# A change to a kernel

A Trainium2 kernel in raw Bass. Each change is traced through the code before it is run; then its result is given, and at the end why.

## The inputs

From the reference program:

~~~python
kernel_name = 'mk_early_fusion_embed_d2_tok_img768_r4_f64e65'
~~~

The reference program's inputs, by name, type and shape:

~~~text
x: float32 [8, 2, 128, 128]
x_txt: int32 [8, 128]
mask_BS_i2_0: int32 [8, 128]
L0_tok_proj_w: float32 [192, 512]
L0_tok_proj_b: float32 [192]
L0_tok_pos_emb: float32 [1, 64, 192]
L0_txt_token_table: float32 [8000, 192]
L0_txt_segm_table: float32 [3, 192]
L0_attn_W_biv: float32 [192, 192]
L0_attn_b_biv: float32 [192]
L0_attn_W_decay: float32 [1, 192]
L0_attn_b_decay: float32 [1]
L0_attn_W_in: float32 [192, 192]
L0_attn_b_in: float32 [192]
L0_ffn_router_w: float32 [192, 8]
L0_ffn_router_b: float32 [8]
L0_ffn_w1: float32 [8, 192, 288]
L0_ffn_b1: float32 [8, 288]
L0_ffn_w2: float32 [8, 288, 192]
L0_ffn_b2: float32 [8, 192]
L1_attn_qkv_w: float32 [576, 192]
L1_attn_proj_w: float32 [192, 192]
L1_attn_proj_b: float32 [192]
L1_ffn_ln_gamma: float32 [192]
L1_ffn_ln_beta: float32 [192]
L1_ffn_router_w: float32 [192, 8]
L1_ffn_w1: float32 [8, 192, 768]
L1_ffn_w2: float32 [8, 768, 192]
~~~

## The kernel

This version passes the check below. Parts that the changes do not touch are left out, as marked.

~~~python
from contextlib import ExitStack
import numpy as np
import concourse.bass as bass
from concourse import mybir
F32 = mybir.dt.float32
BF16 = mybir.dt.bfloat16
I32 = mybir.dt.int32
U32 = mybir.dt.uint32
ALU = mybir.AluOpType
ACT = mybir.ActivationFunctionType
AX = mybir.AxisListType.X
P = 128
B, NPATCH, NTXT, D = 8, 64, 128, 192
T = NPATCH + NTXT
NTOK = B * T
NJ = NTOK // P
NPJ = B * NPATCH // P
KC = 96
NK = D // KC
PD = 512
VOCAB, NSEG = 8000, 3
NB = D // 3
NCH = 4
# ... lines 24 to 34 left out
EPS = 1e-5
TCH = 64
NCHUNK = T // TCH
PBLK = (8,) * 7
# ... lines 39 to 50 stand in the diff
C_TOK = C_RST + NE * NJ
C_PAD = C_TOK + NA
C_PADQ = C_PAD + 1
C_EPS, C_HPI, C_PART, C_MAGIC = C_PADQ + 32, C_PADQ + 33, C_PADQ + 34, C_PADQ + 35
# ... lines 55 to 61 stand in the diff
WQ = 3 * D + NE + 1
DL = D + NE
def build(nc, x, out):
    ctx = ExitStack()
    with ctx:
        def sb(name, shape, dt=F32):
            return ctx.enter_context(nc.sbuf_tensor(name, shape, dt))
        def sem(name):
            return ctx.enter_context(nc.semaphore(name))
# ... lines 71 to 80 left out
        ybuf = nc.dram_tensor("expert_rows", [TOPK * NTOK + 32 * P, D], F32, kind="Internal").ap()
        con = sb("con", [P, NCONST])
# ... lines 83 to 88 stand in the diff
        a1 = sb("a1", [P, NJ, D])
        xT = sb("xT", [P, NK, NTOK])
        st = sb("st", [P, NJ, 6])
# ... lines 92 to 95 left out
        ids = sb("ids", [P, B], I32)
        ids2 = sb("ids2", [P, B], I32)
        segt = sb("segt", [NSEG, D])
        wst = sb("wst", [KC + 1, NK, 4, P])
# ... lines 100 to 149 left out
        Mt = mraw.rearrange("p (t a r c) -> p t a r c", a=NCH, r=3, c=4)
        Mf = mraw.rearrange("p (t a e) -> p e a t", a=NCH, e=12)
        hist = carve(reg1, (T + 1) * NCH * 4).rearrange("p (a c t) -> p t a c", a=NCH, c=4)
        biv = carve(reg1, 3 * NCH * T).rearrange("p (c a t) -> p c a t", c=3, a=NCH)
        dec = carve(reg1, NCH * T).rearrange("p (a t) -> p a t", a=NCH)
        U = NCH * TCH
# ... lines 156 to 169 left out
        negI = carve(reg1, P)
        halfI = carve(reg1, P)
# ... lines 172 to 180 left out
        reg3 = sb("reg3", [P, max(2 * HID1 + RING * D2, 13 * U)])
        setB = Buffers(reg3[:, 0:13 * U], a1f[:, 0:9 * U])
        sets = (setA, setB, setA)
# ... lines 184 to 197 left out
        lab = carve(reg1, B * NTXT)[0:NSEG, :].bitcast(I32)
        lab2 = carve(reg1, B * NTXT)[0:NSEG, :].bitcast(I32)
# ... lines 200 to 205 stand in the diff
        prn = carve(reg1, NK * D)[0:KC, :].rearrange("p (k n) -> p k n", k=NK)
        assert o <= NR1
        w1r = xT[:, :, :].rearrange("p k t -> p (k t)")[:, 0:2 * W1R].rearrange("p (b f) -> p b f", b=2)
# ... lines 209 to 229 left out
        attT = reg3[0:KC + 1, 0:NK * NTOK].rearrange("p (g t) -> p g t", g=NK)
        att = a1
        o = 0
        hact2 = carve(reg3, HID1).rearrange("p (b f) -> p b f", b=2)
        hTs = carve(reg3, HID1).rearrange("p (b f) -> p b f", b=2)
        hT2 = reg3[:, 0:2 * HID1].rearrange("p (b f) -> p b f", b=2)
        xs = carve(reg3, RING * D2).rearrange("p (s n) -> p s n", s=RING)
        ys = a1[:, 0:YRING, :]
# ... lines 238 to 251 stand in the diff
        ring_ready = sem("ring_ready"); hist_copied = sem("hist_copied")
        term_ready = sem("term_ready"); pair_mm = sem("pair_mm"); pair_ready = sem("pair_ready")
# ... lines 254 to 256 left out
        xt_psum = sem("xt_psum"); xT_ready = sem("xT_ready")
        h_ready = sem("h_ready")
        proj_mm = sem("proj_mm"); ev_act = sem("ev_act"); ev_dve = sem("ev_dve")
        sq_ready = sem("sq_ready"); th2_ready = sem("th2_ready"); th_ready = sem("th_ready")
        rk_ready = sem("rk_ready"); turns_ready = sem("turns_ready"); y_ready = sem("y_ready")
        trig_ready = sem("trig_ready"); seg_ev = sem("seg_ev")
        m_ready = sem("m_ready"); cs_ready = sem("cs_ready"); w2_ready = sem("w2_ready"); rd_ready = sem("rd_ready"); neg_ready = sem("neg_ready"); twice_ready = sem("twice_ready")
        q0_ready = sem("q0_ready"); v_ready = sem("v_ready"); vv_ready = sem("vv_ready"); qk_ready = sem("qk_ready")
        sqv_ready = sem("sqv_ready"); asm_mm = sem("asm_mm"); sin_ready = sem("sin_ready"); ld_idw = sem("ld_idw"); base_ready = sem("base_ready"); off_ev = sem("off_ev"); diag_ev = sem("diag_ev"); ev_biv = sem("ev_biv")
# ... lines 266 to 287 left out
        NPAIR = NJ // 2
        NBP = B // 2
        SLOTS = 32
        NGRP = T // SLOTS
        ring = [bank[2 + b][:, :].rearrange("p (t a c) -> p t a c", a=NCH, c=4) for b in range(2)]
# ... lines 293 to 295 left out
        LG_BANK = 6
        X_BANKS = (0, 2)
# ... lines 298 to 304 stand in the diff
            return [i, NPJ + 2 * i, NPJ + 2 * i + 1]
        GROUPS = {1: [list(range(4 * g, 4 * g + 4)) for g in range(3)],
# ... lines 307 to 320 left out
        def tok_rows(dram, first=0):
            return dram[first:first + NTOK, :].rearrange("(j p) n -> p j n", p=P)
        b3 = [P, 3, NCH, TCH]
        def chunk(v, c):
            return v[..., c * TCH:(c + 1) * TCH]
        def dec2(c, n):
            return chunk(dec, c).unsqueeze(1).to_broadcast([P, n, NCH, TCH])
        def entries(c, sl):
            return Mf[:, sl, :, c * TCH:(c + 1) * TCH]
        def theta2(ns, eng, link, c):
            S = sets[c]
            eng.wait_ge(sq_ready, c + 1)
# ... lines 333 to 339 stand in the diff
            nc.scalar.activation(S.th[:, 1], S.th[:, 0], ACT.Sqrt, scale=0.25).then_inc(th_ready, 1)
            if c:
                act.wait_ge(twice_ready, 1)
                nc.scalar.activation(S.rd[:, 0], chunk(dec, c), ACT.Sqrt).then_inc(rd_ready, 1)
        def turns_of(act, link, c):
            S = sets[c]
            act.wait_ge(th_ready, c + 1)
            link(nc.scalar.activation(S.yy[:, 0], S.th[:, 1], ACT.Identity, bias=con[:, C_MAGIC:C_MAGIC + 1],
                                      scale=float(1.0 / np.pi)))
            link(nc.scalar.activation(S.yy[:, 0], S.yy[:, 0], ACT.Identity, bias=con[:, C_MAGIC + 1:C_MAGIC + 2]))
            nc.scalar.activation(S.nn[:, 0], S.yy[:, 0], ACT.Copy, scale=-C1)
            nc.scalar.activation(S.nn[:, 1], S.yy[:, 0], ACT.Copy, scale=-C2).then_inc(turns_ready, 1)
        def trig_of(act, link, c):
# ... lines 353 to 356 left out
            nc.scalar.activation(S.trig[:, 2], S.trig[:, 1], ACT.Sin, bias=con[:, C_HPI:C_HPI + 1],
                                 scale=-1.0).then_inc(trig_ready, 1)
# ... lines 359 to 368 left out
        def load_acc(eng, p):
            wait_scatters(eng, 0)
            buf = (xn, a1)[p]
            rows = tok_rows(ybuf, p * NTOK)
            for g, ab in enumerate(ACC):
                js = slice(*ab)
                eng.dma_start(buf[:, js, :], rows[:, js, :]).then_inc(acc_ld[g], 16)
        @block.sync
        def _(sp):
            sp.dma_start(projT, x["projT"].rearrange("(k p) n -> p k n", p=P)).then_inc(ld_patch, 16)
            for q in range(2):
# ... lines 380 to 389 stand in the diff
                sp.dma_start(rw1[0:KC, k, :], x["rw1"][rows, :]).then_inc(ld_rt, 16)
                sp.dma_start(prw[0:KC, k, 0:D], x["prT"][rows, :]).then_inc(ld_attn, 16)
# ... lines 392 to 407 left out
            for g in range(3):
                js = slice(4 * g, 4 * g + 4)
                sp.wait_ge(xn_ready, NJ + 4 * g + 4)
                sp.dma_start(tok_rows(xd[0])[:, js, :], xn[:, js, :]).then_inc(xd_written, 16)
# ... lines 412 to 425 left out
            sp.dma_start(tok_rows(xd[1][:, 0:D]), xn[:, :, :]).then_inc(xd_written, 16)
            sp.dma_start(tok_rows(xd[1][:, D:DX]), xn[:, :, 0:DX - D]).then_inc(xd_written, 16)
# ... lines 428 to 431 left out
            sp.wait_ge(stored, 16)
            wait_scatters(sp, 1)
# ... lines 434 to 439 stand in the diff
            for b in range(B):
                pool.indirect_dma_start(xn[:, NPJ + b, :], None, x["table"],
                                        bass.IndirectOffsetOnAxis(ap=ids2[:, b:b + 1], axis=0)
                                        ).then_inc(gath[b // 2], 16)
            G = nc.gpsimd
            def angle_left(c):
                S = sets[c]
# ... lines 447 to 449 left out
            def quaternion(c):
# ... lines 451 to 453 left out
                G.tensor_tensor(S.fq[:, 1], S.trig[:, 2], S.rd[:, 0], ALU.mult).then_inc(q0_ready, 1)
                link(G.tensor_tensor(S.fq[:, 0], S.trig[:, 0], S.rd[:, 0], ALU.mult))
                pool.wait_ge(rk_ready, c + 1)
                link(G.tensor_tensor(S.fq[:, 0], S.fq[:, 0], S.rk[:, 0], ALU.mult))
                G.tensor_tensor(S.v, chunk(biv, c), S.fq[:, 0:1].to_broadcast(b3), ALU.mult).then_inc(v_ready, 1)
                pool.wait_ge(v_ready, c)
                G.tensor_tensor(S.vv[:, 0:2], S.v[:, 0:2], S.v[:, 1:3], ALU.mult)
                G.tensor_tensor(S.vv[:, 2], S.v[:, 2], S.v[:, 0], ALU.mult).then_inc(vv_ready, 1)
# ... lines 462 to 468 stand in the diff
            angle_left(1)
            quaternion(1)
# ... lines 471 to 483 left out
            for b, n in enumerate(PBLK):
                i0 = PAIR0 + 2 * sum(PBLK[:b])
# ... lines 486 to 492 stand in the diff
                    for r in range(3):
                        ins = nc.gpsimd.tensor_tensor(term[b % 2][k][:, 0:n, :, r, :],
                                                      second[:, :, :, r, k:k + 1].to_broadcast([P, n, NCH, 4]),
                                                      first[:, :, :, k, :], ALU.mult)
                    ins.then_inc(term_ready, 1)
            for first, end in zip(ODD, ODD[1:]):
                n, i0, i1 = end - first, PAIR0 + 2 * first, PAIR0 + 2 * end
# ... lines 500 to 506 left out
            def route_share(l):
                G = nc.gpsimd
                pool.wait_ge(slot_ready, l + 1)
                for a in range(NAACT, NAP[l]):
                    G.tensor_scalar(oneA[:, a, :], iotab[:, :], slf[:, 2, a:a + 1], None,
                                    ALU.is_equal).then_inc(oneP_ready, 1)
            def expert_dma(l):
# ... lines 514 to 537 left out
                ahead = RING + (3, 2)[l]
# ... lines 539 to 564 left out
            route_share(1)
            expert_dma(1)
# ... lines 567 to 579 stand in the diff
                m = ln_sem(n, g)
                js = ln_cols(n, g)
                act.wait_ge(var_ready, m)
                if n == 4:
                    nc.scalar.activation(sd2[:, 1, js], mv[:, js, 1], ACT.Sqrt, bias=con[:, C_EPS2:C_EPS2 + 1],
                                         scale=1.0 + EPS)
                nc.scalar.activation(sd2[:, 0, js] if n == 4 else std[:, js], mv[:, js, 1], ACT.Sqrt,
                                     bias=con[:, C_EPS:C_EPS + 1]).then_inc(std_ready, 1)
            def ln_norm(n, g, src):
                act.wait_ge(rstd_ready, ln_sem(n, g))
                if n == 2 and g == 0:
                    for i in range(4):
                        last = nc.scalar.activation(nmr[:, i:i + 1], mv[:, i, 0:1], ACT.Identity, scale=rstd[:, i:i + 1])
                    link(last)
                    link(nc.scalar.activation(nmr[:, 0:4], nmr[:, 0:4], ACT.Copy, scale=-1.0))
                for j, i in zip(GROUPS[n][g], range(NJ)[ln_cols(n, g)]):
                    nc.scalar.activation(xn[:, j, :], src[:, j, :], ACT.Identity,
# ... lines 597 to 638 stand in the diff
                nc.scalar.activation(xT[0:KC, :, col:col + 256],
                                     bank[q % 2][0:KC, :].rearrange("p (k t) -> p k t", k=NK),
                                     ACT.Copy).then_inc(xT_ready, 1)
            def norm5(i):
                act.wait_ge(rstd_ready, ln_sem(4, i))
                for n, j in enumerate(trio(i)):
# ... lines 645 to 682 stand in the diff
            nc.scalar.activation(rsum[:, :, :], bank[0][:, n:n + 2 * NE].rearrange("p (v e) -> p v e", v=2),
                                 ACT.Copy).then_inc(rsum_ready, 1)
            def squares_q0(c):
                act.wait_ge(q0_ready, c)
                nc.scalar.activation(sets[c].cs[:, 0], sets[c].fq[:, 1], ACT.Square).then_inc(cs_ready, 1)
            def squares_v(c):
                act.wait_ge(v_ready, c)
                nc.scalar.activation(sets[c].sq, sets[c].v, ACT.Square).then_inc(sqv_ready, 1)
            def keep_diagonal(c):
# ... lines 692 to 694 left out
                nc.scalar.activation(entries(c, slice(10, 11)),
                                     bank[7][:, 0:U].rearrange("p (e a t) -> p e a t", e=1, a=NCH),
                                     ACT.Copy).then_inc(diag_ev, 1)
            def keep_pairs(b):
                act.wait_ge(pair_mm, b + 1)
                nc.scalar.activation(comp[b].rearrange("p i a r c -> p (i a r c)"), bank[PAIR_BANK[b]][:, 0:48 * PBLK[b]],
                                     ACT.Copy).then_inc(pair_ready, 1)
            def keep_off(c):
                for r, (bk, sl) in enumerate(((5, slice(1, 5, 3)), (6, slice(6, 10, 3)), (4, slice(2, 9, 6)))):
# ... lines 704 to 706 left out
                    nc.scalar.activation(entries(c, sl), bank[bk][:, :].rearrange("p (e a t) -> p e a t", e=2, a=NCH),
                                         ACT.Copy).then_inc(off_ev, 1)
# ... lines 709 to 711 left out
            def keep_states(g):
# ... lines 713 to 717 left out
                if g + 1 < NGRP:
                    nc.scalar.activation(hist[:, SLOTS * g + 1:end + 1].rearrange(along),
                                         ring[g % 2].rearrange(along), ACT.Copy).then_inc(hist_copied, 1)
                else:
                    act.wait_ge(odd_mult, 1)
                    nc.scalar.activation(hist[:, SLOTS * g + 2:end + 1:2].rearrange(along),
                                         ring[g % 2][:, 1:SLOTS:2].rearrange(along), ACT.Copy).then_inc(hist_copied, 1)
# ... lines 725 to 750 left out
            def route_share(l):
                act.wait_ge(slot_ready, l + 1)
                for half in range(2):
                    a0, a1_ = half * NAACT // 2, (half + 1) * NAACT // 2
                    for a in range(a0, a1_):
                        last = nc.scalar.activation(oneA[:, a, :], iotab[:, :], ACT.Abs, bias=slf[:, 2, a:a + 1],
                                                    scale=-1.0)
                    link(last)
                    nc.scalar.activation(oneA[:, a0:a1_, :], oneA[:, a0:a1_, :], ACT.Relu,
                                         bias=con[:, C_ONE:C_ONE + 1], scale=-1.0).then_inc(oneS_ready, 1)
            def experts(l, func, hid):
# ... lines 762 to 776 left out
                def copy_w2(i, p, e):
                    if i >= 2:
                        act.wait_ge(g2_mm, l * NT + i - 1)
                    nc.scalar.activation(w2r[:, p, :],
                                         w2b.rearrange("p e c n -> p (e c n)")[:, bass.ds(e * W2R, W2R)],
                                         ACT.Copy).then_inc(w2r_act, 1)
# ... lines 783 to 799 left out
            for ch in range(NCH):
                act.wait_ge(back_mm, 3 + ch)
                nc.scalar.activation(h[:, NPJ + ch:NPJ + ch + 5:4, :].rearrange("p a (n c) -> p a c n", c=3),
                                     bank[TB[ch]][:, 0:3 * LW].rearrange("p (c w) -> p c w", c=3)[:, :, 0:P].rearrange(
                                         "p c (a n) -> p a c n", a=2), ACT.Copy).then_inc(h_added, 1)
# ... lines 805 to 811 left out
            def xt3_evac(q):
                act.wait_ge(xt_psum, XT_BASE[3] + q + 1)
                nc.scalar.activation(xT3[:, q, :], bank[q % 2][:, 0:3 * P], ACT.Copy).then_inc(xT_ready, 1)
            def v_evac(g):
                act.wait_ge(kv_mm, 2 * g + 2)
                for a in range(2):
                    ps = bank[4 + a][:, 0:2 * DL].rearrange("p (j n) -> p j n", j=2)
                    c = slice(3 * a, 3 * a + 7, 6) if g == 0 else slice(6 * g - 5 + a, 6 * g - 1 + a, 3)
                    nc.scalar.activation(lgx[:, c, :], ps[:, :, D:DL], ACT.Copy).then_inc(l3_ev, 1)
                    nc.scalar.activation(vb4[:, 4 * g + a:4 * g + 4:2, :, 0:KC],
                                         ps[:, :, 0:D].rearrange("p j (a n) -> p j a n", a=NK),
                                         ACT.Copy).then_inc(v_ev, 1)
# ... lines 824 to 834 left out
            def att_evac(i):
                act.wait_ge(at_mm, i + 1)
                t = NPJ + 2 * i
                nc.scalar.activation(attT[0:KC, :, t * P:(t + 2) * P],
                                     bank[5][0:KC, :].rearrange("p (g t) -> p g t", g=NK), ACT.Copy).then_inc(at_ev, 1)
                nc.scalar.activation(attT[0:KC, :, i * P:(i + 1) * P],
                                     bank[6][0:KC, 0:2 * P].rearrange("p (g t) -> p g t", g=NK),
                                     ACT.Copy).then_inc(at_ev, 1)
# ... lines 843 to 857 left out
            link(nc.scalar.activation(h[:, t:t + 2, :], b1[:, 0:2 * DL].rearrange("p (j n) -> p j n", j=2)[:, :, 0:D],
                                      ACT.Copy))
# ... lines 860 to 865 left out
        def _(dve):
            link = Chain(dve, dve_self)
# ... lines 868 to 884 stand in the diff
                for j, i in cols[ahead:]:
                    last = V.bn_stats(st[:, i, :], src[:, j, :])
                link(last)
                for j, i in cols:
                    last = V.bn_aggr(mv[:, i, :], st[:, i, :])
                last.then_inc(var_ready, 1)
            def ln_end(n, g):
                js = ln_cols(n, g)
                dve.wait_ge(std_ready, ln_sem(n, g))
                if n == 4:
                    link(V.reciprocal(rs2[:, :, js], sd2[:, :, js]))
                    V.scalar_tensor_tensor(out=nm2[:, :, js], in0=mv[:, js, 0].unsqueeze(1).to_broadcast([P, 2, 3]),
                                           scalar=-1.0, in1=rs2[:, :, js], op0=ALU.mult,
                                           op1=ALU.mult).then_inc(rstd_ready, 1)
                    return
                if n == 2 and g == 0:
                    V.reciprocal(rstd[:, js], std[:, js]).then_inc(rstd_ready, 1)
                    return
                link(V.reciprocal(rstd[:, js], std[:, js]))
                V.scalar_tensor_tensor(out=nmr[:, js], in0=mv[:, js, 0], scalar=-1.0, in1=rstd[:, js],
                                       op0=ALU.mult, op1=ALU.mult).then_inc(rstd_ready, 1)
            def xt_evac_pair(n, q):
                dve.wait_ge(xt_psum, XT_BASE[n] + q + 1)
                V.tensor_copy(xT[0:KC, :, 256 * q:256 * q + 256],
                              bank[q % 2][0:KC, :].rearrange("p (k t) -> p k t", k=NK)).then_inc(xT_ready, 1)
            for q in range(2):
                dve.wait_ge(patch_mm, q + 1)
                last = V.tensor_tensor(h[:, 2 * q:2 * q + 2, :],
                                       bank[q][:, 0:2 * D].rearrange("p (a n) -> p a n", a=2),
                                       bp[:, 0:1, :].to_broadcast([P, 2, D]), ALU.add)
                link(last)
                if q == 0:
                    for j in range(2):
# ... lines 918 to 954 stand in the diff
            link(V.scalar_tensor_tensor(out=S.nn[:, 0], in0=S.yy[:, 0], scalar=-C1, in1=S.th[:, 1],
                                        op0=ALU.mult, op1=ALU.add))
            V.scalar_tensor_tensor(out=S.yy[:, 0], in0=S.yy[:, 0], scalar=-C2, in1=S.nn[:, 0],
                                   op0=ALU.mult, op1=ALU.add).then_inc(y_ready, 1)
            recip_of(dve, V, link, 0)
# ... lines 960 to 966 stand in the diff
            dve.wait_ge(cs_ready, 1)
            V.scalar_tensor_tensor(out=S.th[:, 0], in0=S.cs[:, 0], scalar=0.5, in1=S.rd[:, 0], op0=ALU.subtract,
                                   op1=ALU.mult)
            V.tensor_tensor(setB.trig, S.v, S.sq, ALU.mult)
            V.tensor_tensor(S.qk, S.sq, S.trig[:, 2:3].to_broadcast(b3), ALU.mult)
            V.tensor_tensor(S.vv[:, 0:2], S.v[:, 0:2], S.sq[:, 1:3], ALU.mult)
            link(V.tensor_tensor(S.vv[:, 2], S.v[:, 2], S.sq[:, 0], ALU.mult))
            V.tensor_tensor(entries(0, slice(0, 11, 5)), setB.trig, S.th[:, 0:1].to_broadcast(b3), ALU.add)
# ... lines 975 to 977 left out
                ins = V.tensor_tensor(entries(0, plus), S.vv[:, r], S.qk[:, s], ALU.add)
# ... lines 979 to 984 stand in the diff
            dve.wait_ge(ring_ready, 1)
            def product(t, entries, s, half):
                ch = slice(2 * half, 2 * half + 2)
# ... lines 988 to 1007 left out
            def steps(t0, n):
                for t in range(t0, t0 + n):
                    for half in range(2):
                        product(t, Mt[:, t], t, half)
                    if t % SLOTS == 0 and t >= 2 * SLOTS:
                        dve.wait_ge(hist_copied, t // SLOTS - 1)
                    for half in range(2):
                        total(t + 1, Mt[:, t], t, half)
            steps(0, RECIP_AT)
            recip_of(dve, V, link, 1)
# ... lines 1018 to 1024 stand in the diff
                dve.wait_ge(back_mm, q + 1)
                hv = h[:, q:q + 3:2, :].rearrange("p a (n c) -> p a c n", c=3)
                last = V.tensor_tensor(hv, hv, bank[q][:, 0:384].rearrange("p (c a n) -> p a c n", c=3, a=2),
                                       ALU.add)
            link(last)
            dve.sem_inc(h_added, 1)
            ln_start(2, 0, h)
            pair_steps(1)
            ln_end(2, 0)
# ... lines 1034 to 1044 left out
            V.tensor_reduce(hist[:, i0 + 1:T:2, :, 0:3], dodd, AX, ALU.add).then_inc(odd_ready, 1)
            def top_two(js, is_last):
                for j in js:
                    last = V.max(mx[:, j, :], lgs[:, j, :])
                link(last)
                for j in js:
                    last = V.max_index(ix[:, j, :], mx[:, j, :], lgs[:, j, :])
                if is_last:
                    link(last)
            def route(l):
                b12, b8 = [P, NJ, NE], [P, NE, NJ]
                dve.wait_ge(zero_done, 16 * 4)
                if l == 0:
# ... lines 1058 to 1069 left out
                    for ch in range(NCH):
# ... lines 1071 to 1073 left out
                        last = V.tensor_reduce(lgs[:, NPJ + ch:NPJ + ch + 5:4, :],
# ... lines 1075 to 1077 left out
                    for j in range(NPJ, NJ):
                        last = V.bn_aggr(mv[:, j, :], st[:, j, :])
                    last.then_inc(var_ready, 1)
# ... lines 1081 to 1091 left out
                for k in range(2):
                    last = V.tensor_tensor(oh[:, k], iota[:, 0:NE].unsqueeze(1).to_broadcast(b12),
# ... lines 1094 to 1335 left out
            def scale(i0, i1):
# ... lines 1337 to 1340 left out
            def last_rows():
# ... lines 1342 to 1345 left out
                for n, rows_ in enumerate((b0[:, 0:D], txt[:, 0, 0:D], txt[:, 1, 0:D])):
                    last = V.bn_stats(st[:, 3 * i + n, :], rows_)
                link(last)
                for n in range(3):
                    last = V.bn_aggr(mv[:, 3 * i + n, :], st[:, 3 * i + n, :])
                last.then_inc(var_ready, 1)
# ... lines 1352 to 1386 left out
            scale(3, 4)
# ... lines 1388 to 1391 left out
        def _(pe):
            MM = nc.tensor.matmul
            def keep_busy(n, bk):
                for _ in range(n):
# ... lines 1396 to 1401 stand in the diff
                for jj in range(2):
                    j = 2 * q + jj
                    for k in range(4):
# ... lines 1405 to 1419 stand in the diff
                if n == 2:
                    src = h
                    pe.wait_ge(h_added, 1)
                else:
                    pe.wait_ge(xn_ready, (n - 1) * NJ + 2 * q + 2)
                if m + q >= 2:
                    pe.wait_ge(xT_ready, m + q - 1)
                if n == 3:
                    two = xn[:, 2 * q:2 * q + 2, :].rearrange("p j n -> p (j n)")
                    for v in range(3):
                        ins = nc.tensor.transpose(bank[q % 2][:, v * P:(v + 1) * P], two[:, v * P:(v + 1) * P], ident)
                    ins.then_inc(xt_psum, 1)
                    return
                for k in range(NK):
                    for jj in range(2):
                        ins = nc.tensor.transpose(bank[q % 2][0:KC, (2 * k + jj) * P:(2 * k + jj + 1) * P],
                                                  src[:, cols[jj], k * KC:(k + 1) * KC], ident)
                ins.then_inc(xt_psum, 1)
            def logits():
                pe.wait_ge(pair_ready, len(PBLK))
                pe.wait_ge(xT_ready, XT_BASE[2] + 2)
# ... lines 1441 to 1469 left out
            def experts(l, hid, hc, w1, w2, biased):
# ... lines 1471 to 1495 left out
                def g1(i, p, e):
# ... lines 1497 to 1507 left out
                    for c in range(nhc // 2):
                        for k in range(NK3):
                            for a in range(2):
                                rs = slice(64 * a, 64 * a + 64)
                                col = k * HALF1 + c * hc
# ... lines 1513 to 1569 left out
                for i in range(NT):
                    if i + 2 < NT:
                        t_x(i + 2)
# ... lines 1573 to 1608 stand in the diff
                       start=(k == 0), stop=(k == NK - 1))
            n = (NJ - NPJ) * NE
            for k in range(NK):
# ... lines 1612 to 1618 stand in the diff
                if 1 <= b <= 4:
# ... lines 1620 to 1622 left out
                for k in range(3):
                    pe.wait_ge(term_ready, 3 * b + k + 1)
                    MM(bk, ident, term[b % 2][k][:, 0:n].rearrange("p i a r c -> p (i a r c)"), start=(k == 0), stop=False)
                MM(bk.rearrange("p (i a r c) -> p i a r c", a=NCH, r=3, c=4)[:, :, :, :, 3], ident,
                   Mt[:, i0 + 1:i0 + 2 * n:2, :, :, 3], start=False, stop=True).then_inc(pair_mm, 1)
            def assemble(c):
# ... lines 1629 to 1631 left out
                if c == 1:
                    pe.wait_ge(neg_ready, 1)
# ... lines 1634 to 1641 left out
                MM(pair_of(7, 1), ident, S.sq[:, 2:3], start=False, stop=True).then_inc(asm_mm, 1)
# ... lines 1643 to 1655 left out
            def patches_back():
                pe.wait_ge(hist_copied, NPATCH // SLOTS)
# ... lines 1658 to 1672 left out
            pe.wait_ge(xT_ready, XT_BASE[2] + 2)
# ... lines 1674 to 1710 left out
            def kv_mms(g):
# ... lines 1712 to 1722 left out
                def halves(r, w):
# ... lines 1724 to 1853 left out
def constants():
# ... lines 1855 to 1880 left out
    sinpos = np.where(np.arange(D) % 2 == 0, np.sin(angle), np.cos(angle)).astype(np.float32)
    return c, sinpos
def kernel(**inp):
# ... lines 1884 to 1886 left out
    con, sinpos = constants()
# ... lines 1888 to 1934 left out
    rows = r.results[0]["out"][0:NTOK].reshape(NJ, P, D)
    patches = rows[0:NPJ].reshape(B, NPATCH, D)
    return np.concatenate([patches, rows[NPJ:NJ]], axis=1)
~~~

## The check

Each version is built for the chip and then run in the instruction-level simulator with its race detector on. The run must end, and the outputs must be finite and agree with the reference within bounds. A version can fail by a data race, a semaphore race, a deadlock, NaN or inf, wrong values, a read of memory that it has not written, or a refusal by the build. The simulator fills memory that was never written with NaN and refuses most reads of bytes that still belong to an earlier tile.

## Change 1, to the kernel above

~~~diff
--- before.py
+++ after.py
@@ -39,12 +39,13 @@
 PAIRS = sum(PBLK)
 PAIR0 = T - 2 * PAIRS
 RING = 4
+NWARM = 12
 YRING = 8
 NV = 2
 C1 = 3.140625
 C2 = np.pi - C1
 MAGIC = 1.5 * 2.0 ** 23
-C_ID, C_TRI, C_ONE, C_IOTA, C_MASK = 0, P, 2 * P, 3 * P, 4 * P
+C_ID, C_IOTA, C_MASK = 0, P, 2 * P
 KV = KC + KC // HD
 C_THR = C_MASK + KV
 C_RST = C_THR + NJ
@@ -55,7 +56,9 @@
 C_EPS2 = C_MAGIC + 2
 C_TOK1 = C_EPS2 + 1
 C_LAND = C_TOK1 + NA
-NCONST = C_LAND + 32
+NCON0 = C_LAND + 32
+C_TRI, C_ONE = NCON0, NCON0 + P
+NCONST = NCON0 + 2 * P
 LANDED = [16 * (sum(1 for n in range(NT) if n % YRING == (i - 1) % YRING) + (i - 1) // YRING + 1) if i else 16
           for i in range(32)]
 LAND = (min(LANDED[1:]) - 16, max(LANDED))
@@ -83,6 +86,7 @@
         ident = con[:, C_ID:C_ID + P]
         iota = con[:, C_IOTA:C_IOTA + P]
         sinpos = sb("sinpos", [P, D])
+        segid = sb("segid", [NSEG, 1])
         bp = sb("bp", [P, 2, D])
         h = sb("h", [P, NJ, D])
         xn = sb("xn", [P, NJ, D])
@@ -200,6 +204,7 @@
         lab3 = carve(reg1, B * NTXT)[0:NSEG, :].bitcast(I32)
         ohl = carve(reg1, B * NTXT)[0:NSEG, :]
         zero = a1[:, 0, :]
+        warm = reg3[:, 0:2 * P]
         o = NE * W1R + NE * (HID1 // HC1) * D
         xT3 = carve(reg1, NJ * D).rearrange("p (q n) -> p q n", n=3 * P)
         qkvw = carve(reg1, 3 * WQ).rearrange("p (v n) -> p v n", v=3)
@@ -238,14 +243,14 @@
         psum = ctx.enter_context(nc.psum_tensor("bank", [P, 8 * 512], F32))
         bank = [psum[:, 512 * i:512 * (i + 1)] for i in range(8)]
         two_banks = [psum[:, 1024 * i:1024 * (i + 1)].rearrange("p (s c) -> p s c", s=2) for i in range(4)]
-        ld_con = sem("ld_con"); ld_lab = sem("ld_lab"); ld_ids = sem("ld_ids"); ld_seg = sem("ld_seg")
+        ld_con = sem("ld_con"); ld_con1 = sem("ld_con1"); ld_segid = sem("ld_segid"); warm_ready = sem("warm_ready"); ld_lab = sem("ld_lab"); ld_ids = sem("ld_ids"); ld_seg = sem("ld_seg")
         ld_patch = sem("ld_patch"); ld_half = [sem(f"ld_half{q}") for q in range(2)]
-        ld_pos = sem("ld_pos"); ld_wst = sem("ld_wst")
+        ld_pos = sem("ld_pos"); ld_sin = sem("ld_sin"); ld_wst = sem("ld_wst")
         ld_ffn0 = sem("ld_ffn0"); ld_attn = sem("ld_attn"); ld_ffn1 = sem("ld_ffn1"); ld_rt = sem("ld_rt")
         zero_ready = sem("zero_ready"); zero_done = sem("zero_done");
         ids_ready = sem("ids_ready"); ohl_ready = sem("ohl_ready")
         gath = [sem(f"gath{q}") for q in range(4)]
-        patch_mm = sem("patch_mm"); seg_mm = sem("seg_mm")
+        patch_mm = sem("patch_mm"); seg_mm = sem("seg_mm"); tok_mm = sem("tok_mm")
         ones_ready = sem("ones_ready")
         dve_self = sem("dve_self"); act_self = sem("act_self"); pool_self = sem("pool_self")
         scan_self = [sem("scan_self_a"), sem("scan_self_b")]
@@ -298,7 +303,10 @@
         TB = (0, 1, 4, 5)
         PR_BANK = [(4, 7), (4, 7), (4, 7), (0, 1)]
         NAACT, NAP = 10, (13, 12)
-        UB = [2, 3, 4, 5, 6, 7, 0, 1, 4, 5, 6, 7]
+        biv0 = psum[:, 2 * 512:2 * 512 + 3 * U].rearrange("p (c a t) -> p c a t", c=3, a=NCH)
+        dec0 = psum[:, 2 * 512 + 3 * U:4 * 512].rearrange("p (a t) -> p a t", a=NCH)
+        inj0 = psum[:, 4 * 512:4 * 512 + 3 * U].rearrange("p (c a t) -> p c a t", c=3, a=NCH)
+        BIV_BANK, DEC_BANK, INJ_BANK = (6, 7, 0), 1, (4, 5, 6)
         RECIP_AT = 18
         XT_BASE = {1: 0, 2: NPAIR, 3: NPAIR + 2}
         def trio(i):
@@ -333,7 +341,7 @@
             link(ns.tensor_tensor(S.th[:, 0], S.sq[:, 0], S.sq[:, 1], ALU.add))
             ns.tensor_tensor(S.th[:, 0], S.th[:, 0], S.sq[:, 2], ALU.add).then_inc(th2_ready, 1)
         def squares_of(act, c):
-            nc.scalar.activation(sets[c].sq, chunk(biv, c), ACT.Square).then_inc(sq_ready, 1)
+            nc.scalar.activation(sets[c].sq, chunk(biv, c) if c else biv0, ACT.Square).then_inc(sq_ready, 1)
         def theta_of(act, c):
             S = sets[c]
             act.wait_ge(th2_ready, c + 1)
@@ -380,10 +388,12 @@
                 ts = slice(q * PD // 2, (q + 1) * PD // 2)
                 sp.dma_start(patchT[:, :, ts], x["patchT"].rearrange("(k p) t -> p k t", p=P)[:, :, ts]
                              ).then_inc(ld_half[q], 16)
-            sp.dma_start(con[:, :], x["consts"]).then_inc(ld_con, 16)
+            sp.dma_start(con[:, 0:NCON0], x["consts"][:, 0:NCON0]).then_inc(ld_con, 16)
             for k in range(NK):
                 sp.dma_start(wst[0:KC, k, :, :], x["wst"][k * KC:(k + 1) * KC, :, :]).then_inc(ld_wst, 16)
             sp.dma_start(wst[KC:KC + 1, 1, :, :], x["wst_b"]).then_inc(ld_wst, 16)
+            sp.wait_ge(gath[1], 32)
+            sp.dma_start(con[:, NCON0:NCONST], x["consts"][:, NCON0:NCONST]).then_inc(ld_con1, 16)
             for k in range(NK):
                 rows = slice(k * KC, (k + 1) * KC)
                 sp.dma_start(rw0[0:KC, k, :], x["rw0"][rows, :]).then_inc(ld_rt, 16)
@@ -434,6 +444,7 @@
         @block.gpsimd
         def _(pool):
             link = Chain(pool, pool_self)
+            nc.gpsimd.memset(warm, 1.0).then_inc(warm_ready, 1)
             nc.gpsimd.memset(zero, 0.0).then_inc(zero_ready, 1)
             link(nc.gpsimd.memset(basew, 0.0))
             pool.wait_ge(ids_ready, 1)
@@ -462,7 +473,7 @@
                 pool.wait_ge(q0_ready, c)
                 G.tensor_tensor(S.qk, S.v, S.fq[:, 1:2].to_broadcast(b3), ALU.mult).then_inc(qk_ready, 1)
             theta2(G, pool, link, 1)
-            pool.wait_ge(ev_act, 9)
+            pool.wait_ge(ev_act, 5)
             late = dec[:, :, NPATCH:T]
             G.tensor_scalar(late, late, 1.0, 0.0, ALU.add, ALU.max).then_inc(twice_ready, 1)
             theta2(G, pool, link, 2)
@@ -486,7 +497,7 @@
                 first, second = Mt[:, i0:i0 + 2 * n:2], Mt[:, i0 + 1:i0 + 2 * n:2]
                 pool.wait_ge(m_ready, (i0 + 2 * n - 1) // TCH + 1)
                 if b == 0:
-                    pool.wait_ge(ev_act, 12)
+                    pool.wait_ge(ev_act, 8)
                 if b >= 2:
                     pool.wait_ge(pair_mm, b - 1)
                 for k in range(3):
@@ -567,13 +578,14 @@
         @block.scalar
         def _(act):
             link = Chain(act, act_self)
+            act.dma_start(ids[:, :], x["ids"]).then_inc(ld_ids, 16)
             act.dma_start(lab, x["labels"].partition_broadcast(NSEG)).then_inc(ld_lab, 16)
-            act.dma_start(ids[:, :], x["ids"]).then_inc(ld_ids, 16)
-            act.dma_start(segt[:, :], x["segm"]).then_inc(ld_seg, 16)
-            act.dma_start(sinpos[:, :], x["sinpos"]).then_inc(ld_pos, 16)
+            act.dma_start(segid[:, :], x["consts"][0:NSEG, C_PART:C_PART + 1]).then_inc(ld_segid, 16)
             act.dma_start(bp[0:NPATCH, 0, :], x["pos"]).then_inc(ld_pos, 16)
             act.dma_start(bp[NPATCH:P, 0, :], x["pos"]).then_inc(ld_pos, 16)
             act.dma_start(bp[:, 1, :], x["projb"].partition_broadcast(P)).then_inc(ld_pos, 16)
+            act.dma_start(segt[:, :], x["segm"]).then_inc(ld_seg, 16)
+            act.dma_start(sinpos[:, :], x["sinpos"]).then_inc(ld_sin, 16)
             act.wait_ge(ld_con, 16)
             link(nc.scalar.activation(std[:, 0:1], con[:, C_EPS:C_EPS + 1], ACT.Sqrt))
             def ln_std(n, g):
@@ -597,42 +609,16 @@
                                          bias=nmr[:, i:i + 1], scale=rstd[:, i:i + 1]).then_inc(xn_ready, 1)
             ln_std(1, 0)
             ln_norm(1, 0, h)
-            ln_std(1, 1)
-            ln_std(1, 2)
-            ln_norm(1, 1, h)
-            ln_norm(1, 2, h)
-            def proj_evac(g, ccs=range(4)):
-                for cc in ccs:
-                    u = 4 * g + cc
-                    act.wait_ge(proj_mm, u + 1)
-                    ps = bank[UB[u]]
-                    if g == 0:
-                        halves = [(0, 0, 0, NPATCH), (1, 256, 0, NPATCH)]
-                    else:
-                        halves = [(g - 1, 0, NPATCH, T)]
-                    for hf, col, t0, t1 in halves:
-                        n = NCH * (t1 - t0)
-                        pr = slice(64 * hf, 64 * hf + 64)
-                        if cc == 3:
-                            ins = nc.scalar.activation(
-                                dec[pr, :, t0:t1], ps[pr, col:col + n].rearrange("p (a t) -> p a t", a=NCH),
-                                ACT.Tanh, scale=0.5)
-                        else:
-                            if g == 1:
-                                nc.scalar.activation(biv[pr, cc, :, t0:t1],
-                                                     ps[0:64, col:col + n].rearrange("p (a t) -> p a t", a=NCH),
-                                                     ACT.Copy)
-                            ins = nc.scalar.activation(
-                                Mt[pr, t0:t1, :, cc, 3].rearrange("p t a -> p a t"),
-                                ps[64:128, col:col + n].rearrange("p (a t) -> p a t", a=NCH), ACT.Copy)
-                    ins.then_inc(ev_act, 1)
-            def bivectors(g):
-                for cc in range(3):
-                    u = 4 * g + cc
-                    act.wait_ge(proj_mm, u + 1)
-                    nc.scalar.activation(biv[64:P, cc, :, NPATCH:T],
-                                         bank[UB[u]][0:64, :].rearrange("p (a t) -> p a t", a=NCH),
-                                         ACT.Copy).then_inc(ev_biv, 1)
+            def keep_decay(n, ps, t0, t1):
+                act.wait_ge(proj_mm, n)
+                nc.scalar.activation(dec[:, :, t0:t1], ps, ACT.Tanh, scale=0.5).then_inc(ev_act, 1)
+            def keep_injection(n, cc, ps, t0, t1):
+                act.wait_ge(proj_mm, n)
+                nc.scalar.activation(Mt[:, t0:t1, :, cc, 3].rearrange("p t a -> p a t"), ps, ACT.Copy).then_inc(ev_act, 1)
+            def text(bk):
+                return bank[bk][:, :].rearrange("p (a t) -> p a t", a=NCH)
+            def text_injection(cc):
+                keep_injection(12 + cc, cc, text(INJ_BANK[cc]), NPATCH, T)
             def xt_evac(q):
                 act.wait_ge(xt_psum, q + 1)
                 col = 256 * (q % NPAIR)
@@ -645,38 +631,47 @@
                     q = 3 * i + n
                     nc.scalar.activation(xn[:, j, :], h[:, j, :], ACT.Identity, bias=nm2[:, 1, q:q + 1],
                                          scale=rs2[:, 1, q:q + 1]).then_inc(xn5_ready, 1)
-            nc.scalar.activation(negI, ident, ACT.Copy, scale=-1.0)
-            nc.scalar.activation(halfI, ident, ACT.Copy, scale=-0.5).then_inc(neg_ready, 1)
-            act.wait_ge(ev_dve, 3)
+            xt_evac(1)
+            ln_std(1, 1)
+            ln_norm(1, 1, h)
+            act.wait_ge(proj_mm, 3)
             squares_of(act, 0)
-            proj_evac(0, [0])
+            ln_std(1, 2)
             theta_of(act, 0)
             nc.scalar.activation(scr[:, 0:1], con[:, 0:1], ACT.Silu)
-            proj_evac(0, [3])
-            act.wait_ge(ev_act, 2)
+            keep_decay(4, dec0, 0, NPATCH)
+            act.wait_ge(ld_con1, 16)
+            act.wait_ge(ev_act, 1)
             nc.scalar.activation(setA.rd[:, 0], chunk(dec, 0), ACT.Identity,
                                  bias=con[:, C_ONE:C_ONE + 1]).then_inc(rd_ready, 1)
             trig_of(act, link, 0)
             act.wait_ge(trig_ready, 1)
             nc.scalar.activation(setA.cs[:, 0], setA.trig[:, 2], ACT.Square).then_inc(cs_ready, 1)
+            xt_evac(2)
+            xt_evac(3)
+            ln_norm(1, 2, h)
             xt_evac(4)
             xt_evac(5)
-            proj_evac(0, [1, 2])
-            proj_evac(1)
-            bivectors(2)
+            for cc in range(3):
+                keep_injection(5 + cc, cc, inj0[:, cc], 0, NPATCH)
+            nc.scalar.activation(negI, ident, ACT.Copy, scale=-1.0)
+            nc.scalar.activation(halfI, ident, ACT.Copy, scale=-0.5).then_inc(neg_ready, 1)
+            for cc in range(3):
+                act.wait_ge(proj_mm, 8 + cc)
+                nc.scalar.activation(biv[:, cc, :, NPATCH:T], text(BIV_BANK[cc]), ACT.Copy).then_inc(ev_biv, 1)
+            keep_decay(11, text(DEC_BANK), NPATCH, T)
             act.wait_ge(m_ready, 1)
-            act.wait_ge(ev_act, 8)
             act.wait_ge(ev_biv, 3)
             squares_of(act, 1)
             squares_of(act, 2)
-            proj_evac(2, [3, 0])
-            act.wait_ge(ev_act, 9)
+            text_injection(0)
             theta_of(act, 1)
+            text_injection(1)
             theta_of(act, 2)
             act.wait_ge(zero_done, 16 * 4)
             turns_of(act, link, 1)
             trig_of(act, link, 1)
-            proj_evac(2, [1, 2])
+            text_injection(2)
             act.wait_ge(sums_mm, 1)
             n = (NJ - NPJ) * NE
             nc.scalar.activation(lgx[:, NPJ:NJ, :], bank[0][:, 0:n].rearrange("p (j e) -> p j e", e=NE), ACT.Copy)
@@ -868,17 +863,17 @@
             V = nc.vector
             V.memset(xT[KC:KC + 1, 1, :], 1.0)
             V.memset(xTs[KC:KC + 1, :, 1, :], 1.0).then_inc(ones_ready, 1)
+            dve.wait_ge(ld_lab, 16)
+            link(V.tensor_scalar(lab2, lab, 0, NSEG, ALU.is_lt, ALU.mult))
+            link(V.tensor_tensor(lab3, lab, lab2, ALU.add))
             dve.wait_ge(ld_ids, 16)
             link(V.tensor_scalar(ids2[:, :], ids[:, :], 0, VOCAB, ALU.is_lt, ALU.mult))
             link(V.tensor_tensor(ids2[:, :], ids[:, :], ids2[:, :], ALU.add))
             V.tensor_scalar(ids2[:, :], ids2[:, :], 0, VOCAB - 1, ALU.max, ALU.min).then_inc(ids_ready, 1)
-            dve.wait_ge(ld_lab, 16)
-            dve.wait_ge(ld_con, 16)
-            link(V.tensor_scalar(lab2, lab, 0, NSEG, ALU.is_lt, ALU.mult))
-            link(V.tensor_tensor(lab3, lab, lab2, ALU.add))
             link(V.tensor_scalar(lab2, lab3, 0, NSEG - 1, ALU.max, ALU.min))
-            V.tensor_scalar(ohl, lab2, con[0:NSEG, C_PART:C_PART + 1], None, ALU.is_equal).then_inc(ohl_ready, 1)
-            dve.wait_ge(ld_pos, 64)
+            dve.wait_ge(ld_segid, 16)
+            V.tensor_scalar(ohl, lab2, segid[:, 0:1], None, ALU.is_equal).then_inc(ohl_ready, 1)
+            dve.wait_ge(ld_pos, 48)
             link(V.tensor_tensor(bp[:, 0, :], bp[:, 0, :], bp[:, 1, :], ALU.add))
             def ln_start(n, g, src, ahead=0):
                 cols = list(zip(GROUPS[n][g], range(NJ)[ln_cols(n, g)]))
@@ -918,37 +913,39 @@
                         V.bn_stats(st[:, j, :], h[:, j, :])
             ln_start(1, 0, h, ahead=2)
             ln_end(1, 0)
-            for q in range(4):
-                dve.wait_ge(seg_mm, q + 1)
+            def text_rows(q):
                 V.tensor_tensor(h[:, NPJ + 2 * q:NPJ + 2 * q + 2, :],
                                 bank[4 + q][:, 0:2 * D].rearrange("p (a n) -> p a n", a=2),
                                 sinpos[:, :].unsqueeze(1).to_broadcast([P, 2, D]), ALU.add).then_inc(seg_ev, 1)
-            for q in range(2):
-                xt_evac_pair(1, q)
-            dve.wait_ge(seg_ev, 4)
-            for q in range(4):
-                dve.wait_ge(gath[q], 32)
-                js = slice(NPJ + 2 * q, NPJ + 2 * q + 2)
-                last = V.tensor_tensor(h[:, js, :], h[:, js, :], xn[:, js, :], ALU.add)
-            link(last)
+            dve.wait_ge(ld_sin, 16)
+            dve.wait_ge(tok_mm, 1)
+            text_rows(0)
+            xt_evac_pair(1, 0)
+            dve.wait_ge(tok_mm, 2)
+            text_rows(1)
+            dve.wait_ge(seg_ev, 2)
             ln_start(1, 1, h)
-            ln_start(1, 2, h)
             ln_end(1, 1)
-            ln_end(1, 2)
+            dve.wait_ge(ld_con, 16)
             V.tensor_copy(iotab[:, :], iota)
             V.memset(te[:, 0, 0:1], 0.0)
             V.tensor_copy(colb[:, :], con[:, C_TOK:C_TOK + NA])
             V.tensor_scalar(partb[:, :], con[:, C_PART:C_PART + 1], 1.0, None, ALU.add)
-            for c in range(3):
-                dve.wait_ge(proj_mm, c + 1)
-                for hf in range(2):
-                    ins = V.tensor_copy(biv[64 * hf:64 * hf + 64, c, :, 0:NPATCH],
-                                        bank[UB[c]][0:64, 256 * hf:256 * hf + 256].rearrange("p (a t) -> p a t", a=NCH))
-                ins.then_inc(ev_dve, 1)
-            xt_evac_pair(1, 2)
-            xt_evac_pair(1, 3)
+            dve.wait_ge(seg_mm, 1)
+            text_rows(2)
+            dve.wait_ge(seg_ev, 3)
+            dve.wait_ge(gath[2], 32)
+            js = slice(NPJ + 4, NPJ + 6)
+            link(V.tensor_tensor(h[:, js, :], h[:, js, :], xn[:, js, :], ALU.add))
+            for j in range(NPJ + 4, NPJ + 6):
+                V.bn_stats(st[:, j, :], h[:, j, :])
+            dve.wait_ge(tok_mm, 3)
+            text_rows(3)
+            dve.wait_ge(seg_ev, 4)
+            ln_start(1, 2, h, ahead=2)
             S = setA
             theta2(V, dve, link, 0)
+            ln_end(1, 2)
             dve.wait_ge(th_ready, 1)
             link(V.tensor_scalar(S.yy[:, 0], S.th[:, 1], float(1.0 / np.pi), MAGIC, ALU.mult, ALU.add))
             link(V.tensor_scalar(S.yy[:, 0], S.yy[:, 0], MAGIC, None, ALU.subtract))
@@ -960,7 +957,7 @@
             dve.wait_ge(rk_ready, 1)
             dve.wait_ge(sin_ready, 1)
             link(V.tensor_tensor(S.fq[:, 0], S.trig[:, 0], S.rk[:, 0], ALU.mult))
-            link(V.tensor_tensor(S.v, chunk(biv, 0), S.fq[:, 0:1].to_broadcast(b3), ALU.mult))
+            link(V.tensor_tensor(S.v, biv0, S.fq[:, 0:1].to_broadcast(b3), ALU.mult))
             dve.wait_ge(rd_ready, 1)
             V.tensor_tensor(S.sq, S.v, S.rd[:, 0:1].to_broadcast(b3), ALU.mult).then_inc(w2_ready, 1)
             dve.wait_ge(w2_ready, 1)
@@ -979,6 +976,7 @@
             ins.then_inc(m_ready, 1)
             dve.wait_ge(m_ready, 1)
             dve.wait_ge(ev_act, 4)
+            dve.wait_ge(ld_con1, 16)
             for b in range(2):
                 V.memset(ring[b][:, :, :, 3:4], 1.0)
             V.memset(slot(0)[:, :, 0:3], 0.0).then_inc(ring_ready, 1)
@@ -1018,7 +1016,7 @@
             recip_of(dve, V, link, 2)
             steps(RECIP_AT, TCH - RECIP_AT)
             dve.wait_ge(m_ready, 2)
-            dve.wait_ge(ev_act, 12)
+            dve.wait_ge(ev_act, 8)
             steps(TCH, PAIR0 - TCH)
             pair_steps(0)
             for q in range(2):
@@ -1396,6 +1394,9 @@
                     MM(bank[bk][:, :], con[:, 0:P // 2].bitcast(BF16), con[:, 0:2 * P].bitcast(BF16), start=True, stop=True)
             def rows(k, biased=True):
                 return KC + 1 if (k == NK - 1 and biased) else KC
+            pe.wait_ge(warm_ready, 1)
+            for _ in range(NWARM):
+                MM(bank[7][:, :], warm[:, 0:P // 2].bitcast(BF16), warm.bitcast(BF16), start=True, stop=True)
             pe.wait_ge(ld_patch, 16)
             for q in range(2):
                 pe.wait_ge(ld_half[q], 16)
@@ -1405,15 +1406,19 @@
                         ins = MM(bank[q][:, jj * D:(jj + 1) * D], patchT[:, k, j * P:(j + 1) * P], projT[:, k, :],
                                  start=(k == 0), stop=(k == 3))
                 ins.then_inc(patch_mm, 1)
-            pe.wait_ge(ld_con, 16)
             pe.wait_ge(ohl_ready, 1)
             pe.wait_ge(ld_seg, 16)
             for q in range(4):
                 for jj in range(2):
                     b = 2 * q + jj
                     ins = MM(bank[4 + q][:, jj * D:(jj + 1) * D], ohl[:, b * NTXT:(b + 1) * NTXT], segt[:, :],
-                             start=True, stop=True)
-                ins.then_inc(seg_mm, 1)
+                             start=(jj == 0), stop=(q == 2))
+            ins.then_inc(seg_mm, 1)
+            pe.wait_ge(ld_con, 16)
+            def tokens(q):
+                pe.wait_ge(gath[q], 32)
+                MM(bank[4 + q][:, 0:2 * D], ident, xn[:, NPJ + 2 * q:NPJ + 2 * q + 2, :].rearrange("p j n -> p (j n)"),
+                   start=False, stop=True).then_inc(tok_mm, 1)
             def t_pair(n, q):
                 m = XT_BASE[n]
                 src, cols = xn, (2 * q, 2 * q + 1)
@@ -1573,36 +1578,46 @@
                     if i + 1 < NT:
                         g1(i + 1, (i + 1) % 2, None)
                     g2(i, i % 2, None)
-            def projections(g, ccs=range(4)):
-                pe.wait_ge(xT_ready, 2 * (g + 1))
-                for cc in ccs:
-                    u = 4 * g + cc
-                    if 2 <= u < 6:
-                        pe.wait_ge(seg_ev, u - 1)
-                    if u in (6, 7):
-                        pe.wait_ge(xT_ready, u - 1)
-                    if u >= 8:
-                        pe.wait_ge(ev_act, (4, 4, 5, 6)[u - 8])
-                        pe.wait_ge(ev_dve, 3)
-                    for k in range(NK):
-                        r = rows(k)
-                        ins = MM(bank[UB[u]][:, :], wst[0:r, k, cc, :], xT[0:r, k, 512 * g:512 * g + 512],
-                                 start=(k == 0), stop=(k == NK - 1))
-                    ins.then_inc(proj_mm, 1)
+            def project(ps, cc, w, first, n):
+                for k in range(NK):
+                    r = rows(k)
+                    for hf in range(2):
+                        ins = MM(ps[64 * hf:64 * hf + 64, :], wst[0:r, k, cc, w:w + 64],
+                                 xT[0:r, k, first + n * hf:first + n * hf + n], start=(k == 0), stop=(k == NK - 1))
+                ins.then_inc(proj_mm, 1)
+            def early(v):
+                return v.rearrange("p a t -> p (a t)")
+            tokens(0)
             t_pair(1, 0)
+            tokens(1)
             t_pair(1, 1)
+            keep_busy(2, 3)
             pe.wait_ge(ld_wst, 48)
             pe.wait_ge(ones_ready, 1)
-            projections(0, range(3))
-            t_pair(1, 2)
-            t_pair(1, 3)
-            projections(0, [3])
-            t_pair(1, 4)
-            t_pair(1, 5)
-            projections(1)
-            projections(2)
+            pe.wait_ge(xT_ready, 2)
+            for cc in range(3):
+                project(early(biv0[:, cc]), cc, 0, 0, U)
+            tokens(3)
+            project(early(dec0), 3, 0, 0, U)
+            pe.wait_ge(seg_ev, 2)
+            for cc in range(3):
+                project(early(inj0[:, cc]), cc, 64, 0, U)
+            for q in range(2, NPAIR):
+                t_pair(1, q)
+            pe.wait_ge(xT_ready, NPAIR)
+            pe.wait_ge(seg_ev, 4)
+            for cc in range(3):
+                project(bank[BIV_BANK[cc]], cc, 0, NPJ * P, 512)
+            project(bank[DEC_BANK], 3, 0, NPJ * P, 512)
+            for cc in range(3):
+                if cc < 2:
+                    pe.wait_ge(ev_act, 3 + cc)
+                else:
+                    pe.wait_ge(ev_biv, 1)
+                project(bank[INJ_BANK[cc]], cc, 64, NPJ * P, 512)
             pe.wait_ge(ld_rt, 16 * 7)
-            pe.wait_ge(ev_act, 7)
+            pe.wait_ge(ld_con1, 16)
+            pe.wait_ge(ev_biv, 3)
             for j in range(NPJ, NJ):
                 for k in range(NK):
                     MM(bank[0][:, (j - NPJ) * NE:(j - NPJ + 1) * NE], xT[0:KC, k, j * P:(j + 1) * P], rw0[0:KC, k, :],
@@ -1612,7 +1627,9 @@
                 MM(bank[0][:, n:n + NE], con[0:KC, C_ONE:C_ONE + P], rw0[0:KC, k, :], start=(k == 0), stop=(k == NK - 1))
             MM(bank[0][:, n + NE:n + 2 * NE], xT[KC:KC + 1, 1, 0:P], rw0[KC:KC + 1, 1, :],
                start=True, stop=True).then_inc(sums_mm, 1)
-            pe.wait_ge(ev_act, 12)
+            pe.wait_ge(ev_act, 7)
+            keep_busy(24, 5)
+            pe.wait_ge(ev_act, 8)
             def pair_sums(b):
                 n, i0 = PBLK[b], PAIR0 + 2 * sum(PBLK[:b])
                 bk = bank[PAIR_BANK[b]][:, 0:48 * n]
~~~

### Trace

1. Hunks in order.
- Constants: `C_TRI, C_ONE` move behind `NCON0`; `NWARM` is added.
- Buffers: `segid`, and `warm` over `reg3[:, 0:2 * P]`.
- Semaphores: `ld_con1`, `ld_segid`, `warm_ready`, `ld_sin`, `tok_mm`.
- PSUM: `UB` is replaced by `biv0`, `dec0`, `inj0` and the text banks.
- SP: `con` is loaded in two parts. Pool: a memset, and the `ev_act` thresholds drop to 5 and 8.
- ACT: DMA order, evacuations and new evacuation order. DVE: labels, token rows, `biv0` operand, thresholds.
- PE: warm-up, open segment groups, `tokens`, `project`, new order.

2. Constants. `con[:, 0:NCON0]` signals `ld_con`, the rest `ld_con1`. `C_IOTA` is 128 and `C_MASK` 256, so `keep_busy`'s `con[:, 0:2*P]` lies in the first part. `C_ONE` on ACT follows `act.wait_ge(ld_con1, 16)`, and PE's use follows its own wait. `segid` is read after `ld_segid`. SP's `wait_ge(gath[1], 32)` is met by gathers 2 and 3, which need only ids and labels from ACT's queue. The DVE's wait on `ld_pos` is 48 for the three DMAs left, and `sinpos` has `ld_sin`. These close.

3. Warm-up. Does anything overwrite `warm` under PE? `setB` shares `reg3`; its visible writers come after `proj_mm`, which PE increments in order after the warm matmuls. The values are finite in a BF16 view. Bank 7 is later restarted by segment q=3 with `start=(jj == 0)`.

4. Segment plus token sums. For q=0, jj=0 clears bank 4 and writes columns 0:192; jj=1, without the flag, finds clear bits and overwrites 192:384. `tokens(0)` then adds 384 columns where bits are set. The Trainium skill's PSUM page gives exactly this rule. q=2 gets no token matmul; the DVE adds `xn` after `gath[2]`. The `tok_mm` values 1, 2, 3 go to q=0, 1, 3, matching the DVE's waits. Each read-back of `h` follows `seg_ev` 2, 3 or 4. `ln_norm(1, 1)` and `(1, 2)` overwrite gathered `xn` only after these sums, through `var_ready` and `rstd_ready`.

5. `xT_ready` now has DVE (pair 0) and ACT (pairs 1 to 5) as incrementers. Can `t_pair(1, 2)`, waiting for 1, be met by the wrong one? PE has already passed `pe.wait_ge(xT_ready, 2)`, which needs both. Afterwards only ACT increments: 3, 4, 5, 6. Banks 0 and 1 are reused for text after `NPAIR` = 6.

6. Layout, U = 256. `biv0` is all of bank 2 and columns 0:256 of bank 3; `dec0` is columns 256:512 of bank 3. `inj0` is bank 4 and the first half of bank 5. In `project`, hf=0 writes partitions 0:64 and hf=1 64:128, so each `start` clears its own quadrants. Starting the second half of a bank clears only bits; the first half's finished data stays. Token columns are 0:256 and 256:512, then 512:1024 and 1024:1536, matching the old halves; decay used equal roles of both weight halves before.

7. Reading half a bank while PE writes the other half. For `inj0`: can ACT read `inj0[:,0]` while PE writes `inj0[:,1]` in bank 4? ACT's `keep_injection(5...)` follows `xt_evac(5)`, whose transpose PE issues after all three injection projections. Matmuls complete in program order, so this is ordered.

8. The same question for bank 3. ACT runs `act.wait_ge(proj_mm, 3)` and then `squares_of(act, 0)`, reading `biv0`, 768 columns, the last 256 in bank 3. PE after its third projection runs `tokens(3)`, which waits only on `gath[3]`, then `project(early(dec0), 3, 0, 0, U)` into bank 3, all four quadrants. Is there a PE wait on `sq_ready` or any later ACT signal between? None is printed there: `seg_ev` 2 comes after the `dec0` call and belongs to DVE. So an ACT read and a TensorE write of one bank and the same quadrants are unordered. The columns are disjoint, but the Trainium skill's PSUM page states that disjoint columns of one bank and quadrant still collide and that guarding goes by bank. With `gath[3]` already landed, only the token matmul stands between.

9. The DVE's later read of `biv0` follows `sin_ready`, after ACT's `keep_decay(4, dec0, ...)`, hence after `dec0`. The memset of `ring` in banks 2 and 3 waits for `ev_act` 4, after the ACT reads. So step 8 is the one visible gap there.

10. Thresholds of `ev_act`: decay 1, patch injections 2 to 4, text decay 5, text injections 6 to 8. PE reuses bank 4 at 3, bank 5 at 4, bank 6 at `ev_biv` 1; `keep_busy(24, 5)` follows 7. Pool's 5 covers the text decay, and 8 covers all injections. The removed `ev_dve` waits guarded DVE copies that are gone. `biv` columns 0:64 are no longer written; the visible chunk reads use c=1 and 2, and `biv0` serves c=0.

11. Deadlock. ACT's `ln_std(1, 2)` needs DVE's `text_rows(3)`, which needs `tokens(3)`, which PE issues before the decay. `theta2` on DVE needs `sq_ready` 1, given before `ln_std(1, 2)`; `ln_end(1, 2)` follows `theta2`. `t_pair(1, 4)` needs `xn_ready` 10 from `ln_norm(1, 2)`, which ACT reaches after `xt_evac(3)`, needing only pairs 2 and 3. `text_injection(0)` needs banks released by earlier ACT work. The chain advances.

12. Ranking: values, semaphores and order trace through. A remaining fault is the unordered access to bank 3, ACT's square of `biv0` against the `dec0` matmuls. It is unordered on every schedule, though whether the two overlap in time depends on `gath[3]` and the token matmul's length. A bank conflict is forecast; the doubt is whether disjoint columns are reported.

Verdict before the run: it fails with a data race (chance of passing: 46 in 100).

### Result

The version was refused by the build.

~~~text
ValueError: Your last dimension for in_consts ap.ap=[[841, 3]] isn't contiguous! This results in O(n) DMAs for 1 element each. Fix or silence with `dma_start(..., allow_slow_non_contiguous=True)` or `with nc.allow_non_contiguous_dma(reason=...)`, which add [1, 1] padding
  line 1950, in kernel: build(nc, aps, out)
  line 578, in build: @block.scalar
  line 583, in _: act.dma_start(segid[:, :], x["consts"][0:NSEG, C_PART:C_PART + 1]).then_inc(ld_segid, 16)
~~~

## Why change 1 failed

Another version passed the same check. Against the failing version (the hunks that bear on the fault; 4 others are left out):

~~~diff
--- before.py
+++ after.py
@@ -86,7 +86,7 @@
         ident = con[:, C_ID:C_ID + P]
         iota = con[:, C_IOTA:C_IOTA + P]
         sinpos = sb("sinpos", [P, D])
-        segid = sb("segid", [NSEG, 1])
+        segid = sb("segid", [NSEG, 2])
         bp = sb("bp", [P, 2, D])
         h = sb("h", [P, NJ, D])
         xn = sb("xn", [P, NJ, D])
@@ -304,7 +304,7 @@
         PR_BANK = [(4, 7), (4, 7), (4, 7), (0, 1)]
         NAACT, NAP = 10, (13, 12)
         biv0 = psum[:, 2 * 512:2 * 512 + 3 * U].rearrange("p (c a t) -> p c a t", c=3, a=NCH)
-        dec0 = psum[:, 2 * 512 + 3 * U:4 * 512].rearrange("p (a t) -> p a t", a=NCH)
+        dec0 = psum[:, 4 * 512 + 3 * U:6 * 512].rearrange("p (a t) -> p a t", a=NCH)
         inj0 = psum[:, 4 * 512:4 * 512 + 3 * U].rearrange("p (c a t) -> p c a t", c=3, a=NCH)
         BIV_BANK, DEC_BANK, INJ_BANK = (6, 7, 0), 1, (4, 5, 6)
         RECIP_AT = 18
@@ -580,7 +580,7 @@
             link = Chain(act, act_self)
             act.dma_start(ids[:, :], x["ids"]).then_inc(ld_ids, 16)
             act.dma_start(lab, x["labels"].partition_broadcast(NSEG)).then_inc(ld_lab, 16)
-            act.dma_start(segid[:, :], x["consts"][0:NSEG, C_PART:C_PART + 1]).then_inc(ld_segid, 16)
+            act.dma_start(segid[:, :], x["consts"][0:NSEG, C_PART:C_PART + 2]).then_inc(ld_segid, 16)
             act.dma_start(bp[0:NPATCH, 0, :], x["pos"]).then_inc(ld_pos, 16)
             act.dma_start(bp[NPATCH:P, 0, :], x["pos"]).then_inc(ld_pos, 16)
             act.dma_start(bp[:, 1, :], x["projb"].partition_broadcast(P)).then_inc(ld_pos, 16)
~~~

The refusal falls on `act.dma_start(segid[:, :], x["consts"][0:NSEG, C_PART:C_PART + 1])`. The source is a DRAM tensor whose rows are evidently `NCONST` wide, 841 by the message. One column of `NSEG` = 3 rows has a column dimension of size 1. That dimension is absent from the printed pattern `[[841, 3]]`, so the row dimension counts as the last one. Its step is 841, not 1: three separate single elements, and the builder rejects this unless it is allowed explicitly.

The deciding rule, that a non-contiguous last dimension is refused, comes from the message. The Trainium skill's DMA page gives the cost behind it: such a dimension lowers to one descriptor per element.

The repair widens `segid` to `[NSEG, 2]` and loads `C_PART:C_PART + 2`. The pattern should then end in a contiguous run of two. The second column, `C_PADQ + 35`, is `C_MAGIC`, and only `segid[:, 0:1]` is used. This cures the contiguity refusal without the flag, though the runs are still only 8 bytes. The earlier passing kernel had no such DMA: it loaded `con` whole and took `con[0:NSEG, C_PART:C_PART + 1]` on chip as a scalar operand.

On a chip. The build refuses this version, so no program exists and nothing reaches a chip.

The trace in hindsight. Step 2 went wrong. It covered `segid` with "`segid` is read after `ld_segid`" and closed it with "These close". That settled the order of write and read, and assumed that the DMA itself was legal. The slice `C_PART:C_PART + 1` of a tensor with `NCONST` columns, printed in the added line, already shows a one-element run per row with a wide stride. A check of the DMA pattern would have raised the refusal before any semaphore mattered.

Step 8's conflict in bank 3, between ACT's read of `biv0` and the `dec0` matmuls, is not run in this version, because the build stopped first. It rests on the PSUM page's bank and quadrant rule. The passing version does not have that pair: its `dec0` starts at `4 * 512 + 3 * U`, which with `U` = 256 is columns 256 to 511 of bank 5. Step 12 ranked that possible conflict first without testing the new DMA against the build.

To carry over. When a change adds a DMA that takes a single column of a wide DRAM tensor, write out the source pattern after size-1 dimensions drop and check that its last step is 1, before tracing any semaphores.
